# A change to a kernel

A Trainium2 kernel in raw Bass. Each change is traced through the code before it is run; then its result is given, and at the end why.

## The inputs

The reference program's inputs, by name, type and shape:

~~~text
x: float32 [12500, 128]
src: int32 [412500]
dst: int32 [412500]
edge_attr_64: float32 [412500, 64]
edge_weight: float32 [412500]
L0_gnn_W_msg_w: float32 [128, 192]
L0_gnn_W_msg_b: float32 [128]
L0_gnn_W_msg2_w: float32 [128, 128]
L0_gnn_W_msg2_b: float32 [128]
L0_gnn_W_apply_w: float32 [128, 256]
L0_gnn_W_apply_b: float32 [128]
L1_gnn_W_self: float32 [128, 128]
L1_gnn_b_self: float32 [128]
L1_gnn_W_nb: float32 [128, 128]
L1_gnn_b_nb: float32 [128]
L1_gnn_gamma: float32 [128]
L1_gnn_beta: float32 [128]
~~~

## The kernel

This version passes the check below. Parts that the changes do not touch are left out, as marked.

~~~python
import concourse.bass as bass
from concourse import mybir
from contextlib import ExitStack
F32 = mybir.dt.float32
BF16 = mybir.dt.bfloat16
I32 = mybir.dt.int32
ALU = mybir.AluOpType
ACT = mybir.ActivationFunctionType
AX = mybir.AxisListType
ds = bass.ds
P = 128
N = 12500
E = 412500
DE = 64
G = 4
T = -(-E // (P * G)) * G
EP = T * P
NG = T // G
NBODY = NG // 8
NPOOL = -(-NG // 8)
NTF, NREST = divmod(N, P)
NBATCH = -(-(N + P) // (P * G))
NT = NBATCH * G
NP = NT * P
LEN = EP // P
PARTS = 8
BIG = 3.4028234e38
LN_EPS = 1e-5
NORM_EPS = 1e-9
FILLS = -(-T // 512)
WS = ["wn", "wa1", "w2", "wa2", "wself", "wnb"]
BS = ["b_msg", "b2", "b_apply", "b_self", "b_nb", "gamma", "beta"]
def gnn(nc, x, edge_t, src_ring, dst_halo, dst_tiles, tile_base, weight_flat, mats, we, rows, out):
    p_table = nc.dram_tensor("p_table", (NP, P), F32, kind="Internal").ap()
    h_table = nc.dram_tensor("h_table", (NP, P), F32, kind="Internal").ap()
    ht_rows = nc.dram_tensor("ht_rows", (NBATCH * P, G * P), F32, kind="Internal").ap()
    self_rows = nc.dram_tensor("self_rows", (NP, P), F32, kind="Internal").ap()
    coef_flat = [nc.dram_tensor(n, (EP,), F32, kind="Internal").ap() for n in ("inv_flat", "alpha_flat")]
    with ExitStack() as ctx:
        def sb(name, shape, dt=F32):
            return ctx.enter_context(nc.sbuf_tensor(name, shape, dt))
        def sem(name):
            return ctx.enter_context(nc.semaphore(name))
        acc = sb("acc", [P, NP])
        xq = sb("xq", [P, NT, P])
# ... lines 46 to 59 left out
        onec = sb("onec", [P, 1])
        zeroc = sb("zeroc", [P, 1])
        eps = sb("eps", [P, 1])
        stat6 = sb("stat6", [P, NT, 6])
        mean = sb("mean", [P, NT])
        var = sb("var", [P, NT])
        sc_a = sb("sc_a", [P, NT])
        sc_b = sb("sc_b", [P, NT])
        keep = sb("keep", [P, 4])
# ... lines 69 to 72 left out
        def bias_rows(n):
            return bias3[:, bias_at[n]:bias_at[n] + 1, :].to_broadcast([P, G, P])
        def over4(n):
            return brow[:, BS.index(n):BS.index(n) + 1, :].to_broadcast([P, G, P])
        def four(ap):
            return ap.rearrange("p (t f) -> p t f", f=P)
        def flat(ap):
            return ap.rearrange("p t f -> p (t f)")
        def tiles(ap):
            return [ap[:, t * P:(t + 1) * P] for t in range(G)]
        def batch(c):
            return ds(c * (G * P), G * P)
        def q_rows(c):
            return xq[:, ds(c * G, G), :]
        def q_tile(c, t):
            return flat(xq[:, ds(c * G + t, 1), :])
        def u_tile(c, t):
            return acc[:, ds(c * (G * P) + t * P, P)]
        def of_tile(arr, c, t):
            return arr[:, ds(c * G + t, 1)]
        def scan_arrays(room):
            halo = room[:, 0:LEN + 2].bitcast(I32)
            eq = room[:, 3 * LEN + 2:3 * LEN + 2 + (LEN + 2) // 2].bitcast(BF16)[:, 0:LEN + 1]
            return halo, room[:, 0:LEN], room[:, LEN + 2:2 * LEN + 2], room[:, 2 * LEN + 2:3 * LEN + 2], eq
        cnt_arrays = scan_arrays(acc)
        soft_arrays = scan_arrays(flat(xq[:, :, :]))
        place = [work[:, 512 * n:512 * n + 512] for n in range(10)]
        stage = four(work[:, 10 * 512:])
        wgt = work[:, 10 * 512:10 * 512 + LEN]
        ef_ring, m1t_sb, m2_sb = work[0:DE, 0:2048], place[6:8], place[8:10]
        ring4 = [rows_ring[:, 4 * n:4 * n + 4, :] for n in range(6)]
        normed0, ht0, p_out = ring4[0:2], [flat(r) for r in ring4[2:4]], [flat(r) for r in ring4[4:6]]
        rest, split = flat(rows_ring[:, 24:28, :]), flat(rows_ring[:, 28:30, :]).bitcast(BF16)
        ht_in, sums_in, h2_out = place[4], place[2:4], place[6:10]
        h2_in, h2t, self_out = place[8:10], place[0:2], place[4:6]
        squares, self_in, fin = place[6:8] + place[2:4], place[4:6] + place[8:10], place[0:2]
        banks = [ctx.enter_context(nc.psum_tensor(f"bank{i}", [P, G * P], F32)) for i in range(8)]
        ps_z, ps_m1t, ps_m2, ps_agg = banks[0:2], banks[2:4], banks[4:6], banks[6:8]
        ps_nb = banks[2:6]
        names = """weights_loaded counts_in_loaded soft_in_loaded tile_arrays_loaded pad_zeroed constants_made
            vector_order pool_order pool_turns vector_turns
            bias_ready var0_ready root0_ready normed0_ready normed0_turned ht0_ready p_in_psum p_ready
            ends_ready ends_turned ends_read carry_ready carry_turned carry_read
            less_max_ready exp_ready scalars_ready scalars_stored
            scalars_staged scalars_turned coef_filled sums_zeroed0 dloc_ready x_reloaded
            counts_made m1t_in_psum m1t_ready m2_in_psum m2_ready onehot0_ready sums0_in_psum sums0_added
            ht_loaded pre_in_psum pre_added x1_in_psum x1_added var1_ready root1_ready scale1_ready h2_ready sums_zeroed1
            h2_turned h2t_ready self_in_psum self_ready
            onehot1_ready sums1_in_psum sums1_added
            squares_ready norms_in_psum norm_root_ready nb_sums_copied nb_in_psum u_ready
            unit_arg_ready unit_root_ready var2_ready root2_ready centred_ready scaled_ready fin_ready""".split()
        S = {n: sem(n) for n in names}
        pair_names = "ht_stored p_stored h2_loaded self_stored out_stored edges_loaded idx0_loaded idx1_loaded"
        S2 = {n: [sem(f"{n}_{h}") for h in range(2)] for n in pair_names.split()}
        S2 |= {n: [sem(f"{n}_{h}") for h in range(4)] for n in ("h2_stored", "self_loaded")}
        s_x = [sem(f"x_loaded_{n}") for n in range(4)]
        s_rows = [[sem(f"rows{layer}_gathered_{k}") for k in range(8)] for layer in range(2)]
        s_idx = [S2["idx0_loaded"], S2["idx1_loaded"]]
        block = ctx.enter_context(nc.Block())
        def later(c, lag=1):
            return not isinstance(c, int) or c >= lag
        def each(eng, count, body):
            body(0)
            with eng.Fori(1, count) as c:
                body(c)
        def rounds(eng, body, slots, lag=0):
            for c in range(slots):
                body(c, c, 0)
            with eng.Fori(1, NBATCH // slots) as i:
                for h in range(slots):
                    body(slots * i + h, h, i)
            for c in range(NBATCH // slots * slots, NBATCH + lag):
                body(c, c % slots, c // slots)
        def pairs(eng, body, lag=0):
            rounds(eng, body, 2, lag)
        def used(slots, h):
            return (NBATCH - 1 - h) // slots + 1
        def has(c, lag=0):
            return not isinstance(c, int) or 0 <= c - lag < NBATCH
        def before(c, h, i):
            return c - 1, 1 - h, (i if h else i - 1)
        def bodies(eng, body, between=(), beside=None):
            between = dict(between)
            body(0)
            at = 1
            for stop in [*sorted(between), PRE]:
                if stop > at:
                    with eng.Fori(at, stop) as i:
                        body(i)
                at = stop
                if stop in between:
                    between[stop]()
            beside = beside or body
            beside(PRE)
            with eng.Fori(PRE + 1, PRE + NBATCH - 1) as i:
                beside(i)
            beside(PRE + NBATCH - 1)
            with eng.Fori(PRE + NBATCH, NBODY) as i:
                body(i)
            for i in range(NBODY, NPOOL + 1):
                body(i)
        def live(i, k, lag):
            return not isinstance(i, int) or 0 <= 8 * i + k - lag < NG
        class Order:
            def __init__(self, eng, s):
                self.eng, self.s, self.start, self.n = eng, s, 0, 0
            def link(self, ins):
                self.n += 1
                ins.then_inc(self.s, 1)
                self.eng.wait_ge(self.s, self.start + self.n)
            def rounds(self, body, slots):
                start = self.start + self.n
                def counted(c, h, i):
                    self.start, self.n = start + c, 0
                    body(c, h, i)
                    assert self.n == 1
                rounds(self.eng, counted, slots)
                self.start, self.n = start + NBATCH, 0
        CHUNKS1 = [range(0, 6), range(6, 12), range(12, 18), range(18, 23), range(23, NBATCH)]
        def columns(arr, chunk):
            return arr[:, chunk[0] * G:(chunk[-1] + 1) * G]
        STRIDE = 4
        at_step = [1 + STRIDE * (n + 1) for n in range(11)]
        PRE = at_step[-1] + 6
        parts = [0, 24, 48, 72, NTF]
        @block.sync
        def _(sp):
            def tiled(table, t0, t1):
                return table[t0 * P:t1 * P, :].rearrange("(t p) f -> p t f", p=P)
            def table_rows(table, c):
                return table[ds(c * (G * P), G * P), :].rearrange("(t p) f -> p t f", p=P)
            sp.dma_start(cnt_arrays[0], dst_halo).then_inc(S["counts_in_loaded"], 16)
            sp.dma_start(xq[:, 0:parts[1], :], tiled(x, 0, parts[1])).then_inc(s_x[0], 16)
            sp.dma_start(brow[:, :, :].rearrange("p k f -> p (k f)"), rows.partition_broadcast(P)).then_inc(S["weights_loaded"], 16)
            for n in range(1, 4):
                sp.dma_start(xq[:, parts[n]:parts[n + 1], :], tiled(x, parts[n], parts[n + 1])).then_inc(s_x[n], 16)
            sp.wait_ge(S["pad_zeroed"], 1)
            sp.dma_start(xq[0:NREST, NTF, :], x[NTF * P:N, :]).then_inc(s_x[3], 16)
            sp.dma_start(wmat[:, :, :], mats.rearrange("k p f -> p k f")).then_inc(S["weights_loaded"], 16)
            sp.dma_start(we_sb[:, :], we).then_inc(S["weights_loaded"], 16)
# ... lines 213 to 215 left out
            def store_p(c, h, i):
                if has(c):
                    sp.wait_ge(S["ht0_ready"], c + 1)
                    sp.dma_start(ht_rows[ds(c * P, P), :], ht0[h]).then_inc(S2["ht_stored"][h], 16)
                if has(c, 1):
                    c, h, i = before(c, h, i)
# ... lines 222 to 224 left out
            def store_scalars(n):
                sp.wait_ge(S["scalars_ready"], 1 + 2 * PARTS * n)
                tot = (cnt_arrays, soft_arrays)[n][3]
                sp.dma_start(coef_flat[n].rearrange("(p l) -> p l", p=P), tot).then_inc(S["scalars_stored"], 16)
# ... lines 229 to 233 left out
            def load_idx(layer, half, h, turn=None):
                for k in range(4) if turn is not None else ():
                    sp.wait_ge(s_rows[layer][4 * h + k], 64 * turn)
                sp.dma_start(idx[:, h, :], src_ring[ds(half, 1), :, :].rearrange("a p t -> (a p) t")).then_inc(s_idx[layer][h], 16)
# ... lines 238 to 264 left out
            def load_soft():
                sp.wait_ge(S["coef_filled"], FILLS)
                sp.dma_start(soft_arrays[0], dst_halo).then_inc(S["soft_in_loaded"], 16)
                sp.dma_start(wgt, weight_flat.rearrange("(p l) -> p l", p=P)).then_inc(S["soft_in_loaded"], 16)
# ... lines 269 to 293 left out
            def store_h2(c, h, i):
                sp.wait_ge(S["h2_ready"], c + 1)
                sp.dma_start(table_rows(h_table, c), four(h2_out[h])).then_inc(S2["h2_stored"][h], 16)
            rounds(sp, store_h2, 4)
            for h in range(4):
                sp.wait_ge(S2["h2_stored"][h], 16 * used(4, h))
            def beside1(c, h, i):
                if has(c):
                    if later(c, 2):
                        sp.wait_ge(S["h2_turned"], c - 1)
                    sp.dma_start(four(h2_in[h]), table_rows(h_table, c)).then_inc(S2["h2_loaded"][h], 16)
                if has(c, 2):
                    sp.wait_ge(S["self_ready"], c - 1)
                    sp.dma_start(table_rows(self_rows, c - 2), four(self_out[h])).then_inc(S2["self_stored"][h], 16)
                if later(c):
                    for half in range(2):
                        load_idx(1, 2 * c + half, half, c)
            pairs(sp, beside1, lag=2)
            with sp.Fori(NBATCH + 2, NPOOL) as i:
                for h in range(2):
                    load_idx(1, 2 * i + h, h, i)
            for h in range(2):
                sp.wait_ge(S2["self_stored"][h], 16 * used(2, h))
            def load_self(c, h, i):
                if later(c, 4):
                    sp.wait_ge(S["u_ready"], c - 3)
                sp.dma_start(four(self_in[h]), table_rows(self_rows, c)).then_inc(S2["self_loaded"][h], 16)
            rounds(sp, load_self, 4)
            def store_out(c, h, i):
                sp.wait_ge(S["fin_ready"], c + 1)
                if isinstance(c, int) and (c + 1) * G > NTF:
                    for t in range(c * G, NTF):
                        sp.dma_start(out[t * P:(t + 1) * P, :], four(fin[h])[:, t - c * G, :]).then_inc(S2["out_stored"][h], 16)
                    sp.dma_start(out[NTF * P:N, :], four(fin[h])[0:NREST, NTF - c * G, :]).then_inc(S2["out_stored"][h], 16)
                else:
                    sp.dma_start(table_rows(out, c), four(fin[h])).then_inc(S2["out_stored"][h], 16)
            pairs(sp, store_out)
            extra = NTF - NTF // G * G
            for h in range(2):
                sp.wait_ge(S2["out_stored"][h], 16 * (used(2, h) + (extra if (NBATCH - 1) % 2 == h else 0)))
        @block.gpsimd
        def _(pool):
            pool.memset(xq[:, NTF:NT, :], 0.0).then_inc(S["pad_zeroed"], 1)
            pool.memset(ident[:, :], 0.0).then_inc(S["pool_order"], 1)
            pool.iota(iota[:, :], [[1, P]], base=0, channel_multiplier=0,
                      allow_small_or_imprecise_dtypes=True).then_inc(S["constants_made"], 1)
            pool.memset(ones_b[:, :], 1.0).then_inc(S["constants_made"], 1)
            pool.memset(onec[:, :], 1.0).then_inc(S["constants_made"], 1)
            pool.memset(eps[:, :], LN_EPS).then_inc(S["constants_made"], 1)
            pool.memset(zeroc[:, :], 0.0).then_inc(S["constants_made"], 1)
            pool.wait_ge(S["pool_order"], 1)
            pool.affine_select(out=ident[:, :], in_=ident[:, :], compare_op=ALU.not_equal, fill=1.0,
                               base=0, pattern=[[-1, P]], channel_multiplier=1).then_inc(S["constants_made"], 1)
            def gather(layer, table, i):
                used = (S["m1t_in_psum"], S["sums1_in_psum"])[layer]
                for h in range(2):
                    pool.wait_ge(s_idx[layer][h], 16 * i + 16)
                    for k in range(4):
                        if later(i):
                            pool.wait_ge(used, 8 * i + 4 * h + k - 7)
                        if k == 0 or later(i):
                            pool.sem_inc(S["pool_turns"], 1)
                        if not live(i, 4 * h + k, 0):
                            break
                        for j in range(G):
                            pool.indirect_dma_start(
                                out=rows_ring[:, 16 * h + G * k + j, :], out_offset=None, in_=table[:, :],
                                in_offset=bass.IndirectOffsetOnAxis(ap=idx[:, h, G * k + j:G * k + j + 1], axis=0),
                            ).then_inc(s_rows[layer][4 * h + k], 16)
            pool.wait_ge(S["bias_ready"], 1)
            for h in range(2):
                pool.wait_ge(S2["p_stored"][h], 16 * used(2, h))
                pool.wait_ge(S2["ht_stored"][h], 16 * used(2, h))
            each(pool, NBODY, lambda i: gather(0, p_table, i))
            gather(0, p_table, NBODY)
            with pool.Fori(0, NBATCH) as c:
                pool.wait_ge(S["x1_in_psum"], c + 1)
                pool.sem_inc(S["pool_turns"], 1)
                pool.tensor_copy(acc[:, batch(c)], zeroc[:, :].to_broadcast([P, G * P])).then_inc(S["sums_zeroed1"], 1)
            for h in range(4):
                pool.wait_ge(S2["h2_stored"][h], 16 * used(4, h))
            each(pool, NBODY, lambda i: gather(1, h_table, i))
            gather(1, h_table, NBODY)
            with pool.Fori(0, NBATCH) as c:
                pool.wait_ge(S["centred_ready"], c + 1)
                pool.sem_inc(S["pool_turns"], 1)
                u4 = four(acc[:, batch(c)])
                pool.tensor_tensor(u4, u4, over4("gamma"), ALU.mult).then_inc(S["scaled_ready"], 1)
        @block.scalar
        def _(act):
            act.wait_ge(S["constants_made"], 6)
            act.wait_ge(S["var0_ready"], 1)
            act.activation(sc_a[:, :], var[:, :], ACT.Sqrt, bias=eps[:, :]).then_inc(S["root0_ready"], 1)
            def table_p(c, h, i):
                if has(c):
                    act.wait_ge(S["normed0_turned"], c + 1)
                    if later(c, 2):
                        act.wait_ge(S["p_in_psum"], c - 1)
                        act.wait_ge(S2["ht_stored"][h], 16 * i)
                    act.activation(ht0[h], ps_z[h][:, :], ACT.Relu).then_inc(S["ht0_ready"], 1)
                if has(c, 1):
                    c, h, i = before(c, h, i)
                    act.wait_ge(S["p_in_psum"], c + 1)
                    if later(c, 2):
                        act.wait_ge(S2["p_stored"][h], 16 * i)
                    act.activation(p_out[h], ps_m1t[h][:, :], ACT.Copy).then_inc(S["p_ready"], 1)
            pairs(act, table_p, lag=1)
            def fill(n):
                for q in range(FILLS):
                    act.wait_ge(S["scalars_turned"], n * FILLS + q + 1)
                    width = min(512, T - 512 * q)
                    act.activation(coef[:, 512 * q:512 * q + width], ps_m1t[q % 2][:, 0:width], ACT.Copy).then_inc(S["coef_filled"], 1)
            act.wait_ge(S["counts_made"], 1)
            at0, at1 = 2 * LEN + 2, 3 * LEN + 2
            for a, b_ in ((0, at0), (at1, NP)):
                act.activation(acc[:, a:b_], zeroc[:, :].to_broadcast([P, b_ - a]), ACT.Copy).then_inc(S["sums_zeroed0"], 1)
            act.wait_ge(S["dloc_ready"], 1)
            act.wait_ge(S["scalars_stored"], 16)
            act.activation(acc[:, at0:at1], zeroc[:, :].to_broadcast([P, at1 - at0]), ACT.Copy).then_inc(S["sums_zeroed0"], 1)
            fill(0)
            def layer0(i):
# ... lines 415 to 425 left out
                            act.wait_ge(S["sums0_in_psum"], g - 1)
                        act.activation(m2_sb[slot], ps_m2[slot][:, :], ACT.Relu).then_inc(S["m2_ready"], 1)
            def exponentials():
                act.wait_ge(S["less_max_ready"], PARTS)
                act.activation(wgt, wgt, ACT.Exp).then_inc(S["exp_ready"], 1)
            bodies(act, layer0, {at_step[4]: exponentials})
            def copy_sums(copied, read):
                def body(c, h, i):
                    if later(c, 2):
                        act.wait_ge(read, c - 1)
                    act.activation(sums_in[h], acc[:, batch(c)], ACT.Copy).then_inc(copied, 1)
                pairs(act, body)
            fill(1)
            def scaled_rows(dst, src, c, func):
                for t in range(G):
                    at = c * G + t
                    ins = act.activation(dst(t), src(t), func, bias=mean[:, at:at + 1], scale=sc_a[:, at:at + 1])
                return ins
            for n, chunk in enumerate(CHUNKS1):
                act.wait_ge(S["var1_ready"], n + 1)
                act.activation(columns(sc_a, chunk), columns(var, chunk), ACT.Sqrt, bias=eps[:, :], scale=1.0 / P).then_inc(S["root1_ready"], 1)
                act.wait_ge(S["scale1_ready"], n + 1)
                for c in chunk:
                    h = c % 4
                    if c >= 4:
                        act.wait_ge(S2["h2_stored"][h], 16 * (c // 4))
                    scaled_rows(lambda t: four(h2_out[h])[:, t, :], lambda t: xq[:, c * G + t, :], c, ACT.Relu).then_inc(S["h2_ready"], 1)
            def self_part(c, h, i):
                act.wait_ge(S["h2_turned"], c + 1)
                if later(c, 2):
                    act.wait_ge(S["self_in_psum"], c - 1)
                act.activation(h2t[h], ps_m1t[h][:, :], ACT.Copy).then_inc(S["h2t_ready"], 1)
                act.wait_ge(S["self_in_psum"], c + 1)
                if later(c, 2):
                    act.wait_ge(S2["self_stored"][h], 16 * i)
                act.activation(self_out[h], ps_m2[h][:, :], ACT.Copy).then_inc(S["self_ready"], 1)
            pairs(act, self_part)
            act.wait_ge(S["sums1_added"], T)
            def norms(c, h, i):
                if later(c, 4):
                    act.wait_ge(S["norms_in_psum"], c - 3)
                act.activation(squares[h], acc[:, batch(c)], ACT.Square).then_inc(S["squares_ready"], 1)
            rounds(act, norms, 4)
            act.wait_ge(S["norms_in_psum"], NBATCH)
            act.activation(sc_a[:, :], ps_z[0][:, 0:NT], ACT.Sqrt).then_inc(S["norm_root_ready"], 1)
            copy_sums(S["nb_sums_copied"], S["nb_in_psum"])
            act.wait_ge(S["unit_arg_ready"], 1)
            act.activation(sc_b[:, :], sc_b[:, :], ACT.Sqrt).then_inc(S["unit_root_ready"], 1)
            act.wait_ge(S["var2_ready"], 1)
            act.activation(sc_a[:, :], sc_a[:, :], ACT.Sqrt, bias=eps[:, :]).then_inc(S["root2_ready"], 1)
        @block.vector
        def _(dve):
            order = Order(dve, S["vector_order"])
            link = order.link
            def row_stats(src, c):
                dve.sem_inc(S["vector_turns"], 1)
                for t in range(G):
                    ins = dve.bn_stats(flat(stat6[:, ds(c * G + t, 1), :]), src(c, t))
                return ins
            def mean_and_var():
                me, se, mo, so = (stat6[:, :, n] for n in (1, 2, 4, 5))
                link(dve.tensor_tensor(mean[:, :], me, mo, ALU.subtract))
                link(dve.tensor_tensor(mean[:, :], mean[:, :], mean[:, :], ALU.mult))
                link(dve.scalar_tensor_tensor(var[:, :], mean[:, :], P / 4.0, se, ALU.mult, ALU.add))
                link(dve.tensor_tensor(var[:, :], var[:, :], so, ALU.add))
                link(dve.tensor_scalar(var[:, :], var[:, :], 1.0 / P, None, ALU.mult))
                link(dve.tensor_tensor(mean[:, :], me, mo, ALU.add))
                link(dve.tensor_scalar(mean[:, :], mean[:, :], 0.5, None, ALU.mult))
            def normalise(dst, src, c, scale):
                for t in range(G):
                    ins = dve.tensor_scalar(dst(t), src(c, t), of_tile(mean, c, t), of_tile(scale, c, t), ALU.subtract, ALU.mult)
                return ins
# ... lines 498 to 500 left out
            def cuts(n):
                return [(i * LEN // n, (i + 1) * LEN // n) for i in range(n)]
# ... lines 503 to 535 left out
            def forward(arrays, mask, data, op0, op1, initial, n):
                carried_scan(arrays[2], mask, data, op0, op1, initial, False, n)
# ... lines 538 to 591 left out
            def less_max():
                for a, z in cuts(PARTS):
                    dve.tensor_tensor(wgt[:, a:z], wgt[:, a:z], tot[:, a:z], ALU.subtract).then_inc(S["less_max_ready"], 1)
            def forward_sums():
                dve.wait_ge(S["exp_ready"], 1)
                forward(soft_arrays, same_before, wgt, ALU.mult, ALU.add, 0.0, PARTS)
# ... lines 598 to 601 left out
            def clear_last_tiles():
                dve.wait_ge(S["scalars_stored"], 32)
                dve.memset(xq[:, NTF:NT, :], 0.0).then_inc(S["pad_zeroed"], 1)
# ... lines 605 to 635 left out
            def layer0(i):
                for k in range(8):
                    sums_and_onehots(i, k, 2, 0, S["sums0_in_psum"], S["sums0_added"], S["onehot0_ready"])
# ... lines 639 to 647 left out
            def raw_stats(n, chunk):
                me, se, mo, so = (stat6[:, chunk[0] * G:(chunk[-1] + 1) * G, j] for j in (1, 2, 4, 5))
                mu, v = columns(mean, chunk), columns(var, chunk)
                link(dve.tensor_tensor(mu, me, mo, ALU.subtract))
                link(dve.scalar_tensor_tensor(v, mu, P / 4.0, mu, ALU.mult, ALU.mult))
                link(dve.tensor_tensor(v, v, se, ALU.add))
                return mu, v, me, mo, so
# ... lines 655 to 664 left out
            for n, chunk in enumerate(CHUNKS1):
# ... lines 666 to 675 left out
                link(dve.tensor_tensor(mu, me, mo, ALU.add))
                dve.tensor_tensor(v, v, so, ALU.add).then_inc(S["var1_ready"], 1)
            x1_scale(n, chunk)
            def layer1(i):
                for k in range(8):
                    sums_and_onehots(i, k, 2, 0, S["sums1_in_psum"], S["sums1_added"], S["onehot1_ready"])
# ... lines 682 to 684 left out
            def beside1(i):
                layer1(i)
                dve.tensor_tensor(q_rows(i), q_rows(i), over4("beta"), ALU.add)
            each(dve, NBATCH, beside1)
            with dve.Fori(NBATCH, NBODY) as i:
                layer1(i)
            for i in range(NBODY, NPOOL + 1):
                layer1(i)
            dve.wait_ge(S["norm_root_ready"], 1)
            link(dve.tensor_scalar(sc_a[:, :], sc_a[:, :], NORM_EPS, None, ALU.add))
            link(dve.reciprocal(sc_a[:, :], sc_a[:, :]))
            def u_rows(c, h, i):
                if has(c):
                    dve.wait_ge(S["nb_in_psum"], c + 1)
                    dve.wait_ge(S2["self_loaded"][h], 16 * i + 16)
                for t in range(G) if has(c) else ():
                    ins = dve.scalar_tensor_tensor(u_tile(c, t), ps_nb[h][:, t * P:(t + 1) * P], of_tile(sc_a, c, t),
                                                   four(self_in[h])[:, t, :], ALU.mult, ALU.add)
                if has(c):
                    ins.then_inc(S["u_ready"], 1)
                if has(c, 1):
                    dve.wait_ge(S["u_ready"], c)
                    row_stats(u_tile, c - 1)
            rounds(dve, u_rows, 4, lag=1)
            link(dve.memset(keep[:, 2:3], 0.0))
            mean_and_var()
            link(dve.tensor_tensor(sc_b[:, :], mean[:, :], mean[:, :], ALU.mult))
            link(dve.tensor_tensor(sc_b[:, :], sc_b[:, :], var[:, :], ALU.add))
            dve.tensor_scalar(sc_b[:, :], sc_b[:, :], P / 4.0, None, ALU.mult).then_inc(S["unit_arg_ready"], 1)
            dve.wait_ge(S["unit_root_ready"], 1)
            link(dve.tensor_scalar(sc_b[:, :], sc_b[:, :], NORM_EPS, None, ALU.add))
            link(dve.reciprocal(sc_b[:, :], sc_b[:, :]))
            link(dve.tensor_scalar(sc_b[:, :], sc_b[:, :], 0.5, None, ALU.mult))
            link(dve.tensor_tensor(sc_a[:, :], sc_b[:, :], sc_b[:, :], ALU.mult))
            dve.tensor_tensor(sc_a[:, :], sc_a[:, :], var[:, :], ALU.mult).then_inc(S["var2_ready"], 1)
            dve.wait_ge(S["root2_ready"], 1)
            link(dve.reciprocal(sc_a[:, :], sc_a[:, :]))
            link(dve.tensor_tensor(sc_a[:, :], sc_a[:, :], sc_b[:, :], ALU.mult))
            def last(c, h, i):
                if has(c):
                    normalise(lambda t: u_tile(c, t), u_tile, c, sc_a).then_inc(S["centred_ready"], 1)
                if has(c, 2):
                    dve.wait_ge(S["scaled_ready"], c - 1)
                    if later(c, 4):
                        dve.wait_ge(S2["out_stored"][h], 16 * (i - 1))
                    dve.tensor_tensor(four(fin[h]), four(acc[:, batch(c - 2)]), q_rows(c - 2), ALU.add).then_inc(S["fin_ready"], 1)
            last(0, 0, 0)
            last(1, 1, 0)
            last(2, 0, 1)
            last(3, 1, 1)
            with dve.Fori(2, NBATCH // 2) as i:
                for h in range(2):
                    last(2 * i + h, h, i)
            for c in range(NBATCH // 2 * 2, NBATCH + 2):
                last(c, c % 2, c // 2)
        @block.tensor
        def _(pe):
            def turn(dst, src):
                for d, s in zip(tiles(dst), src):
                    ins = pe.transpose(d, s, ident[:, :])
                return ins
            def products(dst, pairs_of, bias=None):
                if bias is not None:
                    pe.matmul(four(dst), ones_b[:, :], bias_rows(bias), start=True, stop=False)
                for t in range(G):
                    for n, (left, right) in enumerate(pairs_of):
                        ins = pe.matmul(tiles(dst)[t], left[t], right[t] if isinstance(right, list) else right,
                                        start=bias is None and n == 0,
                                        stop=n == len(pairs_of) - 1 and (bias is None or t == G - 1))
                return ins
            def carry(n, back):
                pe.wait_ge(S["ends_ready"], n)
                pe.matmul(ps_z[0][0:1, 0:P], keep[:, 2:3], ident[:, :], start=True, stop=True)
                pe.matmul(ps_z[0][0:1, P:2 * P], keep[:, back:back + 1], ident[:, :], start=True, stop=True).then_inc(S["ends_turned"], 1)
                pe.wait_ge(S["carry_ready"], n)
                at = (3 if back else 2) * P
                pe.matmul(ps_z[1][:, 0:1], rowk[0:1, at:at + P], onec[0:1, 0:1], start=True, stop=True).then_inc(S["carry_turned"], 1)
                pe.wait_ge(S["ends_read"], n)
                pe.wait_ge(S["carry_read"], n)
# ... lines 764 to 781 left out
            def fill(n):
                pe.wait_ge(S["scalars_staged"], 32 * n + 32)
                for q in range(FILLS):
                    if n * FILLS + q > 1:
                        pe.wait_ge(S["coef_filled"], n * FILLS + q - 1)
                    for j in range(4 * q, min(4 * q + 4, T // P + 1)):
                        h = min(P, T - j * P)
                        ins = pe.transpose(ps_m1t[q % 2][:, (j % 4) * P:(j % 4) * P + h], stage[0:h, j, :], ident[0:h, 0:h])
                    ins.then_inc(S["scalars_turned"], 1)
# ... lines 791 to 830 left out
            for c in range(NBATCH):
                if c == 4:
                    fill(1)
                if c >= 2:
                    pe.wait_ge(S["x1_added"], c - 1)
                products(ps_z[c % 2][:, :], [(tiles(acc[:, c * G * P:(c + 1) * G * P]), w["wa2"])]).then_inc(S["x1_in_psum"], 1)
            pe.wait_ge(S["coef_filled"], 2 * FILLS)
            def layer1(i):
                for k in range(8):
                    if live(i, k, 0):
                        g, slot = 8 * i + k, k % 2
                        pe.wait_ge(s_rows[1][k], 64 * i + 64)
                        pe.wait_ge(S["onehot1_ready"], g + 1)
                        if later(g, 2):
                            pe.wait_ge(S["sums1_added"], 4 * g - 4)
                        products(ps_agg[slot][:, :], [([rows_ring[:, G * k + j, :] for j in range(G)], tiles(onehot[:, slot, :]))]).then_inc(S["sums1_in_psum"], 1)
            def beside1(c, h, i):
                pe.wait_ge(S2["h2_loaded"][h], 16 * i + 16)
                if later(c, 2):
                    pe.wait_ge(S["h2t_ready"], c - 1)
                turn(ps_m1t[h][:, :], tiles(h2_in[h])).then_inc(S["h2_turned"], 1)
                layer1(c)
                pe.wait_ge(S["h2t_ready"], c + 1)
                if later(c, 2):
                    pe.wait_ge(S["self_ready"], c - 1)
                products(ps_m2[h][:, :], [(tiles(h2t[h]), w["wself"])], "b_sn").then_inc(S["self_in_psum"], 1)
            pairs(pe, beside1)
            with pe.Fori(NBATCH, NBODY) as i:
                layer1(i)
            layer1(NBODY)
            def norms(c, h, i):
                pe.wait_ge(S["squares_ready"], c + 1)
                for t in range(G):
                    ins = pe.matmul(ps_z[0][:, ds(c * G + t, 1)], squares[h][:, t * P:(t + 1) * P], onec[:, :], start=True, stop=True)
                ins.then_inc(S["norms_in_psum"], 1)
            rounds(pe, norms, 4)
            def neighbours(c, h, i):
                pe.wait_ge(S["nb_sums_copied"], c + 1)
                if later(c, 4):
                    pe.wait_ge(S["u_ready"], c - 3)
                products(ps_nb[h][:, :], [(tiles(sums_in[h % 2]), w["wnb"])]).then_inc(S["nb_in_psum"], 1)
            rounds(pe, neighbours, 4)
_ARGS = ["x", "edge_t", "src_ring", "dst_halo", "dst_tiles", "tile_base", "weight_flat", "mats", "we", "rows"]
def kernel(x, src, dst, edge_attr_64, edge_weight, L0_gnn_W_msg_w, L0_gnn_W_msg_b, L0_gnn_W_msg2_w, L0_gnn_W_msg2_b,
           L0_gnn_W_apply_w, L0_gnn_W_apply_b, L1_gnn_W_self, L1_gnn_b_self, L1_gnn_W_nb, L1_gnn_b_nb, L1_gnn_gamma,
           L1_gnn_beta):
    import numpy as np
    import concourse.bacc as bacc
    from concourse.bass_utils import run_bass_kernel_spmd as run
    c = np.ascontiguousarray
    pad = EP - E
    dst_pad = np.pad(np.asarray(dst), (0, pad), constant_values=N)
    src_pad = np.pad(np.asarray(src), (0, pad))
    ends = np.pad(dst_pad, 1, constant_values=-1)
    edges = np.pad(np.asarray(edge_attr_64), ((0, pad), (0, 0)))
    wm, wa = np.asarray(L0_gnn_W_msg_w), np.asarray(L0_gnn_W_apply_w)
    arrays = {
        "x": c(x),
        "edge_t": c(edges.reshape(EP // 1024, 1024, DE).transpose(0, 2, 1)),
        "src_ring": c(np.pad(src_pad, (0, NPOOL * 32 * P - EP)).reshape(NPOOL * 2, 16, P).transpose(0, 2, 1)),
        "dst_halo": np.stack([ends[p * LEN:p * LEN + LEN + 2] for p in range(P)]),
        "dst_tiles": c(dst_pad.reshape(T, P).T),
        "tile_base": c(dst_pad.reshape(T, P)[:, 0]),
        "weight_flat": np.pad(np.asarray(edge_weight), (0, pad)),
        "mats": np.stack([wm[:, :P].T, wa[:, :P].T, np.asarray(L0_gnn_W_msg2_w).T, wa[:, P:].T,
                          np.asarray(L1_gnn_W_self), np.asarray(L1_gnn_W_nb)]),
        "we": c(wm[:, P:].T),
        "rows": np.concatenate([np.asarray(v) for v in (L0_gnn_W_msg_b, L0_gnn_W_msg2_b, L0_gnn_W_apply_b, L1_gnn_b_self,
                                                        L1_gnn_b_nb, L1_gnn_gamma, L1_gnn_beta)]),
    }
    nc = bacc.Bacc("TRN2", target_bir_lowering=False, num_devices=1)
    ins = [nc.dram_tensor(f"in_{n}", arrays[n].shape, mybir.dt.from_np(arrays[n].dtype), kind="ExternalInput").ap() for n in _ARGS]
    out = nc.dram_tensor("rows_out", (N, P), F32, kind="ExternalOutput").ap()
    gnn(nc, *ins, out)
    r = run(nc, [{f"in_{n}": arrays[n] for n in _ARGS}], core_ids=[0])
    return r.results[0]["rows_out"]
~~~

## The check

Each version is built for the chip and then run in the instruction-level simulator with its race detector on. The run must end, and the outputs must be finite and agree with the reference within bounds. A version can fail by a data race, a semaphore race, a deadlock, NaN or inf, wrong values, a read of memory that it has not written, or a refusal by the build. The simulator fills memory that was never written with NaN and refuses most reads of bytes that still belong to an earlier tile. The race detector takes semaphore waits and drains, with what follows from them, as order. Queue order serves between TensorE's matmuls and transposes, except in the row-tile case below; on another engine it does not order a compute instruction's write after an earlier compute instruction's read, whatever the distance. It also counts as data races, when nothing orders them, two engines on one PSUM bank and 32-partition quadrant, reads included; two matmuls from different row tiles of one tiling mode into one bank and quadrant; and two Pool instructions in which different Q7 cores both read or both write the same 16 partitions, the cores being counted from each operand's start partition. A wait on an engine's compute instruction covers its earlier compute instructions. Most reads of SBUF or PSUM bytes last written under another tensor's name are refused, padding included.

## Change 1, to the kernel above

~~~diff
--- before.py
+++ after.py
@@ -103,9 +103,10 @@
         ring4 = [rows_ring[:, 4 * n:4 * n + 4, :] for n in range(6)]
         normed0, ht0, p_out = ring4[0:2], [flat(r) for r in ring4[2:4]], [flat(r) for r in ring4[4:6]]
         rest, split = flat(rows_ring[:, 24:28, :]), flat(rows_ring[:, 28:30, :]).bitcast(BF16)
-        ht_in, sums_in, h2_out = place[4], place[2:4], place[6:10]
+        ht_in, h2_out = place[4], place[6:10]
         h2_in, h2t, self_out = place[8:10], place[0:2], place[4:6]
-        squares, self_in, fin = place[6:8] + place[2:4], place[4:6] + place[8:10], place[0:2]
+        squares, self_in = place[6:8] + place[2:4], place[4:6] + place[8:10]
+        fin = [flat(r) for r in ring4[0:4]]
         banks = [ctx.enter_context(nc.psum_tensor(f"bank{i}", [P, G * P], F32)) for i in range(8)]
         ps_z, ps_m1t, ps_m2, ps_agg = banks[0:2], banks[2:4], banks[4:6], banks[6:8]
         ps_nb = banks[2:6]
@@ -119,12 +120,12 @@
             ht_loaded pre_in_psum pre_added x1_in_psum x1_added var1_ready root1_ready scale1_ready h2_ready sums_zeroed1
             h2_turned h2t_ready self_in_psum self_ready
             onehot1_ready sums1_in_psum sums1_added
-            squares_ready norms_in_psum norm_root_ready nb_sums_copied nb_in_psum u_ready
-            unit_arg_ready unit_root_ready var2_ready root2_ready centred_ready scaled_ready fin_ready""".split()
+            squares_ready norms_in_psum norm_root_ready nb_in_psum u_ready
+            unit_arg_ready unit_root_ready var2_ready root2_ready scale2_ready centred_ready scaled_ready fin_ready""".split()
         S = {n: sem(n) for n in names}
-        pair_names = "ht_stored p_stored h2_loaded self_stored out_stored edges_loaded idx0_loaded idx1_loaded"
+        pair_names = "ht_stored p_stored h2_loaded self_stored edges_loaded idx0_loaded idx1_loaded"
         S2 = {n: [sem(f"{n}_{h}") for h in range(2)] for n in pair_names.split()}
-        S2 |= {n: [sem(f"{n}_{h}") for h in range(4)] for n in ("h2_stored", "self_loaded")}
+        S2 |= {n: [sem(f"{n}_{h}") for h in range(4)] for n in ("h2_stored", "self_loaded", "out_stored")}
         s_x = [sem(f"x_loaded_{n}") for n in range(4)]
         s_rows = [[sem(f"rows{layer}_gathered_{k}") for k in range(8)] for layer in range(2)]
         s_idx = [S2["idx0_loaded"], S2["idx1_loaded"]]
@@ -189,6 +190,7 @@
                 rounds(self.eng, counted, slots)
                 self.start, self.n = start + NBATCH, 0
         CHUNKS1 = [range(0, 6), range(6, 12), range(12, 18), range(18, 23), range(23, NBATCH)]
+        CHUNKS2 = [range(0, 5), range(5, 11), range(11, 17), range(17, 22), range(22, NBATCH)]
         def columns(arr, chunk):
             return arr[:, chunk[0] * G:(chunk[-1] + 1) * G]
         STRIDE = 4
@@ -319,18 +321,19 @@
                     sp.wait_ge(S["u_ready"], c - 3)
                 sp.dma_start(four(self_in[h]), table_rows(self_rows, c)).then_inc(S2["self_loaded"][h], 16)
             rounds(sp, load_self, 4)
-            def store_out(c, h, i):
+            stored = [0] * 4
+            for c in range(NBATCH):
+                h = c % 4
                 sp.wait_ge(S["fin_ready"], c + 1)
-                if isinstance(c, int) and (c + 1) * G > NTF:
-                    for t in range(c * G, NTF):
-                        sp.dma_start(out[t * P:(t + 1) * P, :], four(fin[h])[:, t - c * G, :]).then_inc(S2["out_stored"][h], 16)
+                whole = range(c * G, min(NTF, (c + 1) * G))
+                sp.dma_start(out[whole[0] * P:(whole[-1] + 1) * P, :].rearrange("(t p) f -> p t f", p=P),
+                             four(fin[h])[:, 0:len(whole), :]).then_inc(S2["out_stored"][h], 16)
+                stored[h] += 1
+                if len(whole) < G:
                     sp.dma_start(out[NTF * P:N, :], four(fin[h])[0:NREST, NTF - c * G, :]).then_inc(S2["out_stored"][h], 16)
-                else:
-                    sp.dma_start(table_rows(out, c), four(fin[h])).then_inc(S2["out_stored"][h], 16)
-            pairs(sp, store_out)
-            extra = NTF - NTF // G * G
-            for h in range(2):
-                sp.wait_ge(S2["out_stored"][h], 16 * (used(2, h) + (extra if (NBATCH - 1) % 2 == h else 0)))
+                    stored[h] += 1
+            for h in range(4):
+                sp.wait_ge(S2["out_stored"][h], 16 * stored[h])
         @block.gpsimd
         def _(pool):
             pool.memset(xq[:, NTF:NT, :], 0.0).then_inc(S["pad_zeroed"], 1)
@@ -374,10 +377,9 @@
                 pool.wait_ge(S2["h2_stored"][h], 16 * used(4, h))
             each(pool, NBODY, lambda i: gather(1, h_table, i))
             gather(1, h_table, NBODY)
-            with pool.Fori(0, NBATCH) as c:
+            for c in range(NBATCH):
                 pool.wait_ge(S["centred_ready"], c + 1)
-                pool.sem_inc(S["pool_turns"], 1)
-                u4 = four(acc[:, batch(c)])
+                u4 = four(acc[:, c * G * P:(c + 1) * G * P])
                 pool.tensor_tensor(u4, u4, over4("gamma"), ALU.mult).then_inc(S["scaled_ready"], 1)
         @block.scalar
         def _(act):
@@ -429,12 +431,6 @@
                 act.wait_ge(S["less_max_ready"], PARTS)
                 act.activation(wgt, wgt, ACT.Exp).then_inc(S["exp_ready"], 1)
             bodies(act, layer0, {at_step[4]: exponentials})
-            def copy_sums(copied, read):
-                def body(c, h, i):
-                    if later(c, 2):
-                        act.wait_ge(read, c - 1)
-                    act.activation(sums_in[h], acc[:, batch(c)], ACT.Copy).then_inc(copied, 1)
-                pairs(act, body)
             fill(1)
             def scaled_rows(dst, src, c, func):
                 for t in range(G):
@@ -461,18 +457,30 @@
                 act.activation(self_out[h], ps_m2[h][:, :], ACT.Copy).then_inc(S["self_ready"], 1)
             pairs(act, self_part)
             act.wait_ge(S["sums1_added"], T)
-            def norms(c, h, i):
-                if later(c, 4):
-                    act.wait_ge(S["norms_in_psum"], c - 3)
-                act.activation(squares[h], acc[:, batch(c)], ACT.Square).then_inc(S["squares_ready"], 1)
-            rounds(act, norms, 4)
-            act.wait_ge(S["norms_in_psum"], NBATCH)
-            act.activation(sc_a[:, :], ps_z[0][:, 0:NT], ACT.Sqrt).then_inc(S["norm_root_ready"], 1)
-            copy_sums(S["nb_sums_copied"], S["nb_in_psum"])
-            act.wait_ge(S["unit_arg_ready"], 1)
-            act.activation(sc_b[:, :], sc_b[:, :], ACT.Sqrt).then_inc(S["unit_root_ready"], 1)
-            act.wait_ge(S["var2_ready"], 1)
-            act.activation(sc_a[:, :], sc_a[:, :], ACT.Sqrt, bias=eps[:, :]).then_inc(S["root2_ready"], 1)
+            def squared(chunk):
+                for c in chunk:
+                    if c >= 4:
+                        act.wait_ge(S["norms_in_psum"], c - 3)
+                    act.activation(squares[c % 4], acc[:, c * G * P:(c + 1) * G * P], ACT.Square).then_inc(S["squares_ready"], 1)
+            def norm_roots(n, chunk):
+                act.wait_ge(S["norms_in_psum"], chunk[-1] + 1)
+                act.activation(columns(sc_a, chunk), columns(ps_z[0], chunk), ACT.Sqrt).then_inc(S["norm_root_ready"], 1)
+            squared(CHUNKS2[0])
+            norm_roots(0, CHUNKS2[0])
+            for n, chunk in enumerate(CHUNKS2):
+                after = CHUNKS2[n + 1] if n + 1 < len(CHUNKS2) else ()
+                if after:
+                    squared(after)
+                    norm_roots(n + 1, after)
+                act.wait_ge(S["unit_arg_ready"], n + 1)
+                act.activation(columns(sc_b, chunk), columns(sc_b, chunk), ACT.Sqrt).then_inc(S["unit_root_ready"], 1)
+                act.wait_ge(S["var2_ready"], n + 1)
+                act.activation(columns(var, chunk), columns(var, chunk), ACT.Sqrt, bias=eps[:, :]).then_inc(S["root2_ready"], 1)
+                act.wait_ge(S["scale2_ready"], n + 1)
+                for c in chunk:
+                    def rows(t):
+                        return acc[:, (c * G + t) * P:(c * G + t + 1) * P]
+                    scaled_rows(rows, rows, c, ACT.Identity).then_inc(S["centred_ready"], 1)
         @block.vector
         def _(dve):
             order = Order(dve, S["vector_order"])
@@ -690,53 +698,80 @@
                 layer1(i)
             for i in range(NBODY, NPOOL + 1):
                 layer1(i)
-            dve.wait_ge(S["norm_root_ready"], 1)
-            link(dve.tensor_scalar(sc_a[:, :], sc_a[:, :], NORM_EPS, None, ALU.add))
-            link(dve.reciprocal(sc_a[:, :], sc_a[:, :]))
-            def u_rows(c, h, i):
-                if has(c):
-                    dve.wait_ge(S["nb_in_psum"], c + 1)
-                    dve.wait_ge(S2["self_loaded"][h], 16 * i + 16)
-                for t in range(G) if has(c) else ():
-                    ins = dve.scalar_tensor_tensor(u_tile(c, t), ps_nb[h][:, t * P:(t + 1) * P], of_tile(sc_a, c, t),
+            def invert_norms(n, chunk):
+                rn = columns(sc_a, chunk)
+                dve.wait_ge(S["norm_root_ready"], n + 1)
+                link(dve.tensor_scalar(rn, rn, NORM_EPS, None, ALU.add))
+                link(dve.reciprocal(rn, rn))
+            def u_rows(c):
+                h = c % 4
+                dve.wait_ge(S["nb_in_psum"], c + 1)
+                dve.wait_ge(S2["self_loaded"][h], 16 * (c // 4) + 16)
+                for t in range(G):
+                    at = c * G + t
+                    ins = dve.scalar_tensor_tensor(acc[:, at * P:(at + 1) * P], ps_nb[h][:, t * P:(t + 1) * P], sc_a[:, at:at + 1],
                                                    four(self_in[h])[:, t, :], ALU.mult, ALU.add)
-                if has(c):
-                    ins.then_inc(S["u_ready"], 1)
-                if has(c, 1):
-                    dve.wait_ge(S["u_ready"], c)
-                    row_stats(u_tile, c - 1)
-            rounds(dve, u_rows, 4, lag=1)
-            link(dve.memset(keep[:, 2:3], 0.0))
-            mean_and_var()
-            link(dve.tensor_tensor(sc_b[:, :], mean[:, :], mean[:, :], ALU.mult))
-            link(dve.tensor_tensor(sc_b[:, :], sc_b[:, :], var[:, :], ALU.add))
-            dve.tensor_scalar(sc_b[:, :], sc_b[:, :], P / 4.0, None, ALU.mult).then_inc(S["unit_arg_ready"], 1)
-            dve.wait_ge(S["unit_root_ready"], 1)
-            link(dve.tensor_scalar(sc_b[:, :], sc_b[:, :], NORM_EPS, None, ALU.add))
-            link(dve.reciprocal(sc_b[:, :], sc_b[:, :]))
-            link(dve.tensor_scalar(sc_b[:, :], sc_b[:, :], 0.5, None, ALU.mult))
-            link(dve.tensor_tensor(sc_a[:, :], sc_b[:, :], sc_b[:, :], ALU.mult))
-            dve.tensor_tensor(sc_a[:, :], sc_a[:, :], var[:, :], ALU.mult).then_inc(S["var2_ready"], 1)
-            dve.wait_ge(S["root2_ready"], 1)
-            link(dve.reciprocal(sc_a[:, :], sc_a[:, :]))
-            link(dve.tensor_tensor(sc_a[:, :], sc_a[:, :], sc_b[:, :], ALU.mult))
-            def last(c, h, i):
-                if has(c):
-                    normalise(lambda t: u_tile(c, t), u_tile, c, sc_a).then_inc(S["centred_ready"], 1)
-                if has(c, 2):
-                    dve.wait_ge(S["scaled_ready"], c - 1)
-                    if later(c, 4):
-                        dve.wait_ge(S2["out_stored"][h], 16 * (i - 1))
-                    dve.tensor_tensor(four(fin[h]), four(acc[:, batch(c - 2)]), q_rows(c - 2), ALU.add).then_inc(S["fin_ready"], 1)
-            last(0, 0, 0)
-            last(1, 1, 0)
-            last(2, 0, 1)
-            last(3, 1, 1)
-            with dve.Fori(2, NBATCH // 2) as i:
-                for h in range(2):
-                    last(2 * i + h, h, i)
-            for c in range(NBATCH // 2 * 2, NBATCH + 2):
-                last(c, c % 2, c // 2)
+                ins.then_inc(S["u_ready"], 1)
+            def u_stats(c):
+                dve.wait_ge(S["u_ready"], c + 1)
+                for t in range(G):
+                    at = c * G + t
+                    ins = dve.bn_stats(stat6[:, at, :], acc[:, at * P:(at + 1) * P])
+                return ins
+            def unit_arg(n, chunk):
+                mu, v, me, mo, so = raw_stats(n, chunk)
+                k = columns(sc_b, chunk)
+                link(dve.tensor_tensor(mu, me, mo, ALU.add))
+                link(dve.tensor_tensor(v, v, so, ALU.add))
+                link(dve.tensor_scalar(v, v, 1.0 / P, None, ALU.mult))
+                link(dve.scalar_tensor_tensor(k, mu, 0.25, mu, ALU.mult, ALU.mult))
+                link(dve.tensor_tensor(k, k, v, ALU.add))
+                dve.tensor_scalar(k, k, P / 4.0, None, ALU.mult).then_inc(S["unit_arg_ready"], 1)
+            def unit_scale(n, chunk):
+                k, v, s = columns(sc_b, chunk), columns(var, chunk), columns(sc_a, chunk)
+                dve.wait_ge(S["unit_root_ready"], n + 1)
+                link(dve.tensor_scalar(k, k, NORM_EPS, None, ALU.add))
+                link(dve.reciprocal(k, k))
+                link(dve.tensor_scalar(k, k, 0.5, None, ALU.mult))
+                link(dve.tensor_tensor(s, k, k, ALU.mult))
+                dve.tensor_tensor(v, v, s, ALU.mult).then_inc(S["var2_ready"], 1)
+            def last_scale(n, chunk):
+                k, v, s, mu = (columns(a, chunk) for a in (sc_b, var, sc_a, mean))
+                dve.wait_ge(S["root2_ready"], n + 1)
+                link(dve.reciprocal(v, v))
+                link(dve.tensor_tensor(s, v, k, ALU.mult))
+                dve.scalar_tensor_tensor(mu, mu, -0.5, s, ALU.mult, ALU.mult).then_inc(S["scale2_ready"], 1)
+            def finish(c):
+                dve.wait_ge(S["scaled_ready"], c + 1)
+                if c >= 4:
+                    dve.wait_ge(S2["out_stored"][c % 4], 16 * (c // 4))
+                dve.tensor_tensor(four(fin[c % 4]), four(acc[:, c * G * P:(c + 1) * G * P]), xq[:, c * G:c * G + G, :], ALU.add).then_inc(S["fin_ready"], 1)
+            finished = 0
+            invert_norms(0, CHUNKS2[0])
+            u_rows(0)
+            for n, chunk in enumerate(CHUNKS2):
+                for m, c in enumerate(chunk):
+                    if c + 1 < NBATCH:
+                        if c == chunk[-1]:
+                            invert_norms(n + 1, CHUNKS2[n + 1])
+                        u_rows(c + 1)
+                    ins = u_stats(c)
+                    if n and m == 0:
+                        unit_scale(n - 1, CHUNKS2[n - 1])
+                    if n and m == 1:
+                        last_scale(n - 1, CHUNKS2[n - 1])
+                    if n > 1 and finished < CHUNKS2[n - 1][0]:
+                        finish(finished)
+                        finished += 1
+                link(ins)
+                unit_arg(n, chunk)
+            while finished < CHUNKS2[n - 1][0]:
+                finish(finished)
+                finished += 1
+            unit_scale(n, chunk)
+            last_scale(n, chunk)
+            for c in range(finished, NBATCH):
+                finish(c)
         @block.tensor
         def _(pe):
             def turn(dst, src):
@@ -858,18 +893,25 @@
             with pe.Fori(NBATCH, NBODY) as i:
                 layer1(i)
             layer1(NBODY)
-            def norms(c, h, i):
+            pe.wait_ge(S["sums1_added"], T)
+            def norms(c):
                 pe.wait_ge(S["squares_ready"], c + 1)
                 for t in range(G):
-                    ins = pe.matmul(ps_z[0][:, ds(c * G + t, 1)], squares[h][:, t * P:(t + 1) * P], onec[:, :], start=True, stop=True)
+                    at = c * G + t
+                    ins = pe.matmul(ps_z[0][:, at:at + 1], squares[c % 4][:, t * P:(t + 1) * P], onec[:, :], start=True, stop=True)
                 ins.then_inc(S["norms_in_psum"], 1)
-            rounds(pe, norms, 4)
-            def neighbours(c, h, i):
-                pe.wait_ge(S["nb_sums_copied"], c + 1)
-                if later(c, 4):
+            def neighbours(c):
+                if c >= 4:
                     pe.wait_ge(S["u_ready"], c - 3)
-                products(ps_nb[h][:, :], [(tiles(sums_in[h % 2]), w["wnb"])]).then_inc(S["nb_in_psum"], 1)
-            rounds(pe, neighbours, 4)
+                products(ps_nb[c % 4][:, :], [(tiles(acc[:, c * G * P:(c + 1) * G * P]), w["wnb"])]).then_inc(S["nb_in_psum"], 1)
+            for c in CHUNKS2[0]:
+                norms(c)
+            for n, chunk in enumerate(CHUNKS2):
+                after = CHUNKS2[n + 1] if n + 1 < len(CHUNKS2) else ()
+                for m, c in enumerate(chunk):
+                    neighbours(c)
+                    for later_c in () if m < 2 else after[2 * (m - 2):2 * (m - 1)] if m + 1 < len(chunk) else after[2 * (m - 2):]:
+                        norms(later_c)
 _ARGS = ["x", "edge_t", "src_ring", "dst_halo", "dst_tiles", "tile_base", "weight_flat", "mats", "we", "rows"]
 def kernel(x, src, dst, edge_attr_64, edge_weight, L0_gnn_W_msg_w, L0_gnn_W_msg_b, L0_gnn_W_msg2_w, L0_gnn_W_msg2_b,
            L0_gnn_W_apply_w, L0_gnn_W_apply_b, L1_gnn_W_self, L1_gnn_b_self, L1_gnn_W_nb, L1_gnn_b_nb, L1_gnn_gamma,
~~~

### Trace

1. The diff, in order.
   - Views: `sums_in` goes; `fin` moves from `place[0:2]` to four slots, `ring4[0:4]` (`rows_ring` 0 to 15).
   - Semaphores: `nb_sums_copied` removed, `scale2_ready` added, `out_stored` grows from 2 to 4.
   - `CHUNKS2`: batches 0-4, 5-10, 11-16, 17-21, 22-24.
   - Sync: stores are unrolled over 25 batches, after `rounds(sp, load_self, 4)`.
   - Pool: the gamma loop is unrolled and `pool_turns` dropped there.
   - Scalar: `copy_sums` goes; squares, roots and centring work by chunk on `ps_z[0]`, `sc_a`, `sc_b`, `var` and `acc`.
   - Vector: normalisation by chunk, with `finish` interleaved.
   - Tensor: `neighbours` reads `acc` directly, and `norms` is interleaved.

2. Constants. N = 12500 gives NTF = 97, NREST = 84, NBATCH = 25, NT = 100. E = 412500 gives T = 3224, NG = 806, NBODY = 100. The chunks cover 0 to 24 once each. The semaphore total grows by two, from about 115, below the 256 on the core, of which some are reserved.

3. Does `fin` in `rows_ring` collide with the layer-1 gathers? The PE waits `s_rows[1][k]` before its product. The Scalar queue passes `act.wait_ge(S["sums1_added"], T)`, which follows every product, and `fin` is written after `scaled_ready`, which descends from that. Closed by that wait; the tensor name is unchanged.

4. Can Scalar's read of bank 0 in `norm_roots` meet a PE write of later norm columns? `norm_roots(0)` waits for `norms_in_psum` 5. The next bank-0 write, `norms(5)`, waits for `squares_ready` 6, raised by an activation issued after that Sqrt, and such a wait covers earlier Scalar instructions. For a middle chunk, `norm_roots(2)` waits 17, and `norms(17)` needs `squares_ready` 18, again after it. Each matmul has `start=True` on one column; bits are cleared but older columns keep their data. Closed.

5. Is `acc` overwritten while still read? `u_rows(c)` waits `nb_in_psum` c+1, which covers PE's read, and its chunk's `norm_root_ready`, raised after the squares' reads. Scalar's in-place `Identity` waits `scale2_ready`, which is after `link(ins)` on the statistics. Pool waits `centred_ready`, and Vector waits `scaled_ready`. No unordered pair here. `neighbours(c)` reuses bank `c % 4` after `u_ready` c-3, hence after `u_rows(c-4)`.

6. Values. `mu = me + mo` is twice the mean; `0.25*mu*mu` is the squared mean; `mu*(-0.5)*s` is minus mean times scale. `Identity` with that bias and scale `s` gives (u - mean)*s, as before. `raw_stats` is printed and supplies mean difference and variance sum. Arithmetic agrees.

7. `ins.then_inc` through `link(ins)` comes after a `finish` may have been emitted. At the last batch of a chunk (m = 4, 5, 5, 4, 2) neither `unit_scale` nor `last_scale` falls between, so no other link is counted there and the order value is consistent.

8. Does early `finish` fit the sync queue? Sync's program is `rounds(sp, load_self, 4)` first, all 25 loads, then the store loop. Each load has
   `if later(c, 4): sp.wait_ge(S["u_ready"], c - 3)`.
   So load 4 waits for 1, load 20 for 17, load 21 for 18, load 24 for 21. No store is issued before `u_ready` reaches 21. In the old code Vector raised all 25 `u_ready` before it wrote any `fin`.
   Now `finish(c)` contains
   `if c >= 4: dve.wait_ge(S2["out_stored"][c % 4], 16 * (c // 4))`.
   Which batch index first reaches `finish(4)`?

9. Vector's loop by hand. Chunk 0 (n = 0): batches 0 to 4 issue `u_rows` 1 to 5, no finish. Chunk 1: batches 5 to 10 issue `u_rows` 6 to 11; `n > 1` is false, no finish. Chunk 2, limit `CHUNKS2[1][0]` = 5:
   - c = 11: `u_rows(12)`, `finish(0)`.
   - c = 12: `u_rows(13)`, `finish(1)`.
   - c = 13: `u_rows(14)`, `finish(2)`.
   - c = 14: `u_rows(15)`, `finish(3)`.
   - c = 15: `u_rows(16)`, `finish(4)`.
   - c = 16: would issue `u_rows(17)`.

   The first four finishes have no store wait. At `finish(4)` Vector waits for `out_stored[0]` of 16, the store of batch 0. By then `u_rows` 0 to 16 are done, so `u_ready` is 17.

10. Where is sync at `u_ready` = 17? Load 20 waits for 17 and goes out. Load 21 (`Fori` pass i = 5, h = 1) waits for 18. Only `u_rows(17)` raises 18, and Vector issues it at c = 16, behind the blocked `finish(4)`. The store of batch 0 stands behind loads 21 to 24 in sync's program. Vector waits for the store, sync waits for Vector. Could another increment free either? `out_stored[0]` is raised only by stores in that loop; `u_ready` only by `u_rows`. Nothing else raises either one. The cycle is closed on every schedule.

11. Could something stop the run before `finish(4)`? For chunk 0, PE issues `norms(5..10)` after `neighbours` 2, 3 and 4, so `norm_roots(1)` completes; Vector reaches `unit_arg(0)`; Scalar answers `unit_root_ready`, `var2` and `root2`; `scale2_ready` 1 lets Scalar centre batches 0 to 4; Pool follows. So `finish(0)` to `finish(3)` proceed and the stall is at the fifth. The last store count, 8 on slot 0 (7 batches plus the 84-row piece), would be consistent but is never reached.

12. Weighing: races on bank 0, `acc` and `rows_ring` close by waits, and the arithmetic agrees. The Vector/sync cycle at `finish(4)` against `load_self(21)` follows from printed lines alone and does not depend on timing. The forecast is a deadlock.

Verdict before the run: it deadlocks (chance of passing: 3 in 100).

### Result

The version deadlocked.

~~~text
DeadlockException: Deadlock detected!
simulate(): machine quiescent with 67 timeline(s) still parked — deadlock:
  core 0 I-1649: parked on SemWait { wait: SyncWait { sync_type: semaphore, id: 169, ant_name: Some("centred_ready"), wait_mode: sem_ge_imm, wait_value: Some(12), wait_reg: None }, receive_overhead_ns: 35 }
  core 0 I-16773: parked on SemWait { wait: SyncWait { sync_type: semaphore, id: 194, ant_name: Some("out_stored_0"), wait_mode: sem_ge_imm, wait_value: Some(16), wait_reg: None }, receive_overhead_ns: 7 }
[cut]
~~~

## Trying a fix

Steps 8 to 10 found it: `out_stored_0` at 16 is Vector's wait in `finish(4)`. `centred_ready` at 12 is Pool's, starved behind it; the rest is cut. Sync must issue store 0 after load 12 and before load 21; a lag of 16 batches does so.

~~~diff
--- before.py
+++ after.py
@@ -321,7 +321,11 @@
                     sp.wait_ge(S["u_ready"], c - 3)
                 sp.dma_start(four(self_in[h]), table_rows(self_rows, c)).then_inc(S2["self_loaded"][h], 16)
-            rounds(sp, load_self, 4)
             stored = [0] * 4
-            for c in range(NBATCH):
+            for turn in range(NBATCH + 16):
+                if turn < NBATCH:
+                    load_self(turn, turn % 4, turn // 4)
+                c = turn - 16
+                if c < 0:
+                    continue
                 h = c % 4
                 sp.wait_ge(S["fin_ready"], c + 1)
~~~

Store 0 follows load 16, and load 21 follows store 4. Vector's `finish(4)` then needs only store 0, already in the queue. For later batches, `finish(j)` needs loads no later than 12 + j while load 17 + j is held by store j, so no cycle remains. Slot counts stay 7, 6, 6, 6 plus the 84-row piece. The risk is a race or wrong value in the tail that the deadlock hid; the printed waits appear to cover it. Chance of passing: 86 in 100.

The patched version passed the check.

The run confirms that the `finish(4)` cycle is gone and that no race or wrong value shows behind it; it was not run on a chip. The patch cures the fault. It gives up some freedom: loads 17 to 24 each stand behind a store. Issuing the stores from another queue could also break the cycle, if that queue's own order allows it; this was not run. "needs only store 0" omits `scaled_ready`, and "no later than 12 + j" holds to j = 4; from j = 5 to 11 it is 13 + j, still below 17 + j, and from j = 12 on it is load 24, the last.

## Why change 1 failed

A queue runs its entries in program order, so a transfer that a slot-reuse wait needs must not stand behind one that needs later progress from the waiting engine. The rule comes from the in-order waits of the sync and Vector blocks.

The passing kernel had the same load order, but its Vector raised all 25 `u_ready` before any `fin`.

A chip would hang too (not run): the Trainium skill's hang page lists unsatisfiable semaphore waits as a cause.

The trace in hindsight. The forecast was right, and steps 8 to 10 decided it. Recounted, their numbers hold, as do the chunk trips, the norms schedule (5 to 10 after neighbours 2, 3 and 4), and the eight stores on slot 0.

One slip in step 11: "Scalar answers `unit_root_ready`, `var2` and `root2`". Vector raises `var2_ready`; Scalar waits on it. The finding does not rest on this.

The result settles the doubt in step 11: nothing stopped the run earlier. The finding rested on printed lines alone; step 3's point that `sums1_added` follows every product leans on `sums_and_onehots`, whose body is left out. The race closures in steps 3 to 5 are borne out by the pass of the patched version, whose hunk leaves those lines alone.

To carry over. When a change interleaves two phases on one engine, check that every queue serving both phases issues their transfers in a compatible order: find the first slot-reuse wait and see which earlier entries of the other queue still need progress from the waiting engine.
